# A change to a kernel

A Trainium2 kernel in raw Bass. Each change is traced through the code before it is run; then its result is given, and at the end why.

## The inputs

From the reference program:

~~~python
kernel_name = 'mk_adj_resnorm_d2_adj_r2_02f29c'
~~~

The reference program's inputs, by name, type and shape:

~~~text
x: float32 [4096, 256]
adj: float32 [4096, 4096]
L0_gnn_W: float32 [256, 256]
L0_gnn_b: float32 [256]
L1_gnn_ptr: int32 [33]
L1_gnn_Wq: float32 [256, 256]
L1_gnn_bq: float32 [256]
L1_gnn_Wk: float32 [256, 256]
L1_gnn_bk: float32 [256]
L1_gnn_Wv: float32 [256, 256]
L1_gnn_bv: float32 [256]
~~~

## The kernel

This version passes the check below. Parts that the changes do not touch are left out, as marked.

~~~python
import concourse.bass as bass
from concourse import mybir
from contextlib import ExitStack
def gnn_then_graph_attention(nc, x, adj, W0, b0, ptr, Wq, bq, Wk, bk, Wv, bv, out):
    F32, F32R, BF16, I32 = mybir.dt.float32, mybir.dt.float32r, mybir.dt.bfloat16, mybir.dt.int32
    ALU, ACT, AX = mybir.AluOpType, mybir.ActivationFunctionType, mybir.AxisListType
    P = 128
    N, F = x.shape
    NPTR = ptr.shape[0]
    GRAPH = 2048 // (NPTR - 1)
    KT = F // P
    RT = N // P
    ST = 8
    NS = RT // ST
    CW = 512
    NC = N // CW
    JT = CW // P
    SLOTS = 4
    DT = (NPTR - 1) * GRAPH // P
    DN = N - DT * P
# ... lines 21 to 23 left out
    SCALE = float(F) ** -0.5
    EPS = 1e-5
    OUTSIDE = 1e30
# ... lines 27 to 29 left out
    x_tiles = x.rearrange("(t p) f -> p t f", p=P)
# ... lines 31 to 38 left out
    def outside_count(s, n):
        return sum(has_outside(a, b) for a in range(NS) for b in range(NC) if (a, b) <= (s, n))
    ctx = ExitStack()
    with ctx:
        def sem(name):
            return ctx.enter_context(nc.semaphore(name))
        def tensors(stack):
            return lambda name, shape, dt: stack.enter_context(nc.sbuf_tensor(name, shape, dt))
        sb = tensors(ctx)
        y = sb("y", [P, RT, F], F32)
        ident = sb("ident", [P, P], F32)
        identb = sb("identb", [P, P], BF16)
        zerob = sb("zerob", [P, CW], BF16)
        degp = sb("degp", [P, RT, NS], F32)
        deg = sb("deg", [P, RT], F32)
        rdeg = sb("rdeg", [P, RT], F32)
        least = sb("least", [P, RT, NC], F32)
        zpart = sb("zpart", [P, RT, NC], F32)
        ebias = sb("ebias", [P, SLOTS, ST], F32)
        g_hi = sb("g_hi", [P, KT, F], F32R)
        g_lo = sb("g_lo", [P, KT, F], F32R)
        wv_hi = sb("wv_hi", [P, KT, F + 2], F32R)
        wv_lo = sb("wv_lo", [P, KT, F + 2], F32R)
# ... lines 62 to 67 stand in the diff
        sb1 = tensors(layer1)
        hid = sb1("hid", [P, RT, 2 * F], F32R)
        adjb = sb1("adjb", [P, SLOTS, ST, CW], F32)
        anat = sb1("anat", [P, 2, ST, CW], BF16)
        at = sb1("at", [P, JT, ST * P], F32R)
        layer1.close()
        early = ExitStack()
# ... lines 75 to 87 stand in the diff
        bq_in, bk_in, bb_in = vecs[:, 0:2], vecs[:, 2:4], vecs[:, 4:6]
        ptr_f, ptr_d = vecs[0:NPTR, 6:7], vecs[0:NPTR, 7:8]
# ... lines 90 to 95 stand in the diff
        xd_lo = sbr("xd_lo", [P, KT, DN], F32R)
        vd = sbr("vd", [P, DN // P, 2 * F], F32R)
        td_hi = sbr("td_hi", [P, KT, 2 * P], F32R)
        td_lo = sbr("td_lo", [P, KT, 2 * P], F32R)
        res = sbr("res", [P, 4, F], F32)
        fin = sbr("fin", [P, 4, F], F32)
        ts_hi = sbr("ts_hi", [P, KT, 2 * P], F32R)
        ts_lo = sbr("ts_lo", [P, KT, 2 * P], F32R)
        xs_again = sbr("xs_again", [P, DT, F], F32)
        adjd = sbr("adjd", [P, 2, DN], F32)
        ptd_hi = sbr("ptd_hi", [P, 2, CW], F32R)
        ptd_lo = sbr("ptd_lo", [P, 2, CW], F32R)
        sadj = sbr("sadj", [P, 2, P], F32)
# ... lines 109 to 120 stand in the diff
        vs_lo = sbr("vs_lo", [P, 2, F], F32R)
        sp_ = sbr("sp_", [P, 2, P], F32)
        pts_hi = sbr("pts_hi", [P, 2 * P], F32R)
        pts_lo = sbr("pts_lo", [P, 2 * P], F32R)
        rs = sbr("rs", [P, 2, F], F32)
        a_fill = sbr("a_fill", [P, 4096 - 4 * KT * P - 4 * F - 2 * P - 4 * P - 2 * F], F32)
# ... lines 127 to 172 left out
        x_loaded = [sem(f"x_loaded{q}") for q in range(4)]
        w0_loaded = sem("w0_loaded")
        w0_hi_ready = sem("w0_hi_ready")
        w0_split = sem("w0_split")
        xt_done = sem("xt_done")
        xt_hi_ready = sem("xt_hi_ready")
        xt_lo_ready = sem("xt_lo_ready")
        hid_done = sem("hid_done")
        hsum_ready = sem("hsum_ready")
        hid_hi_ready = sem("hid_hi_ready")
        hid_lo_ready = sem("hid_lo_ready")
        slot_loaded = [sem(f"slot_loaded{q}") for q in range(SLOTS)]
        a_ready = sem("a_ready")
        a_used = sem("a_used")
        t_done = sem("t_done")
        at_ready = [sem(f"at_ready{j}") for j in range(JT)]
        mm_done = sem("mm_done")
        acc_free = sem("acc_free")
# ... lines 191 to 193 left out
        deg_ready = sem("deg_ready")
# ... lines 195 to 227 left out
        weights_loaded = sem("weights_loaded")
        ones_ready = sem("ones_ready")
        weights_sums = sem("weights_sums")
        weights_products = sem("weights_products")
        weights_hi = sem("weights_hi")
        weights_split = sem("weights_split")
        ptr_step = sem("ptr_step")
        ptr_far = sem("ptr_far")
        branch_ready = sem("branch_ready")
# ... lines 237 to 240 left out
        outside_done = sem("outside_done")
        again_loaded = sem("again_loaded")
        small_again_loaded = sem("small_again_loaded")
        consts_ready = sem("consts_ready")
        cross_ready = sem("cross_ready")
        d_res = sem("d_res")
# ... lines 247 to 253 stand in the diff
        vd_ps = sem("vd_ps")
        vd_hi_ready = sem("vd_hi_ready")
        vd_lo_ready = sem("vd_lo_ready")
# ... lines 257 to 309 left out
        def hid_bank(g, q):
            return 4 + 2 * (g % 2) + q // 2, (q % 2) * F
# ... lines 312 to 316 left out
        def small_stat(name, u=None):
            at_ = 32 + 2 * ("mx", "t", "m", "bias", "dm", "out", "zs", "z", "rz").index(name)
            return tiny[:, at_:at_ + 2] if u is None else tiny[:, at_ + u:at_ + u + 1]
        rstd_d, shift_d = tiny[:, 50:66], tiny[:, 66:82]
        rstd_s, shift_s = tiny[:, 82:84], tiny[:, 84:86]
        rstd_r, shift_r = tiny[:, 86:90], tiny[:, 90:94]
        scratch = [[tiny[:, 94 + 12 * par + 4 * q:98 + 12 * par + 4 * q] for q in range(3)] for par in range(2)]
# ... lines 324 to 332 stand in the diff
                sp.dma_start(bq_in, bq.rearrange("(k p) -> p k", p=P)).then_inc(weights_loaded, 16)
# ... lines 334 to 341 stand in the diff
                    if k >= SLOTS:
                        before = divmod(k - SLOTS, NC)
                        sp.wait_ge(a_ready, k - SLOTS + 1)
                        if has_outside(*before):
                            sp.wait_ge(outside_done, outside_count(*before))
                    if k == SLOTS - 1:
                        sp.wait_ge(weights_split, 2)
                        sp.wait_ge(branch_ready, 1)
                    sp.dma_start(adjb[:, n % SLOTS], adj_chunks[BLOCKS[s], column_chunk(s, n)]).then_inc(slot_loaded[n % SLOTS], 16)
            sp.wait_ge(branch_ready, 1)
# ... lines 352 to 358 stand in the diff
                sp.dma_start(xs_again[:], x_tiles[:, 0:DT, :]).then_inc(small_again_loaded, 16)
                sp.wait_ge(outside_done, outside_all)
                def load_dense(i, e):
                    sp.dma_start(adjd[:, e, :], adj_rows[i + DT, :, DT * P:N]).then_inc(adjd_loaded[e], 16)
# ... lines 363 to 388 left out
            with sp.Else():
                sp.wait_ge(mm_done, JT * NC * NS)
                sp.dma_start(xre[:], x_tiles).then_inc(xre_loaded, 16)
# ... lines 392 to 398 left out
                sp.dma_start(gbv[:, 0:F], bv[None, :].to_broadcast((P, F))).then_inc(g_loaded, 16)
                sp.dma_start(ptri[0:NPTR, :], ptr[:, None]).then_inc(g_loaded, 16)
# ... lines 401 to 408 left out
        def _(pool):
            nc.gpsimd.memset(ident[:], 0.0).then_inc(ident_zeroed, 1)
            nc.gpsimd.memset(zerob[:], 0.0).then_inc(ident_zeroed, 1)
            nc.gpsimd.memset(ones_in, 1.0).then_inc(ones_ready, 1)
            nc.gpsimd.iota(ptr_want, pattern=[[0, 1]], base=0, channel_multiplier=GRAPH).then_inc(ones_ready, 1)
            pool.wait_ge(ident_zeroed, 2)
            nc.gpsimd.affine_select(out=ident[:], in_=ident[:], compare_op=ALU.not_equal, fill=1.0, base=0,
# ... lines 416 to 421 stand in the diff
                    for h in range(2):
                        rows, w = slice(h * GRAPH, (h + 1) * GRAPH), adjb[h * GRAPH:(h + 1) * GRAPH, n]
                        for q in range(JT):
                            last = nc.gpsimd.memset(w[:, JT * n + q, q * P + h * GRAPH:q * P + (h + 1) * GRAPH], OUTSIDE)
                    last.then_inc(masked, 1)
# ... lines 427 to 441 stand in the diff
                    step = [6 * group]
                    def link(ins):
# ... lines 444 to 457 left out
                    tt(shift, mean, rstd, ALU.mult).then_inc(ready, 1)
                def mask_small(m):
# ... lines 460 to 462 left out
                    nc.gpsimd.tensor_tensor(sadjm[:], sadj[:], cross[:], ALU.add).then_inc(sadj_masked, 1)
                for g in range(DG):
# ... lines 465 to 470 stand in the diff
                nc.gpsimd.memset(fin[:, 0, 0:1], 0.0).then_inc(normed, 4)
                nc.gpsimd.memset(fin[:, 1, 0:1], 0.0).then_inc(fin_free, 1)
                def results_std(m, group, par):
                    pool.wait_ge(bn_ready, 4 * m + 4)
                    reciprocal_std(group, par, 4, bn[:, 18:22, :], rstd_r, shift_r, rstd_ready)
# ... lines 476 to 487 left out
            with pool.Else():
                pool.wait_ge(xn_ready, RT)
                nc.gpsimd.memset(ones[:], 1.0).then_inc(g_ones, 1)
                nc.gpsimd.iota(iota[0:NPTR, :], pattern=[[1, N]], base=0, channel_multiplier=0).then_inc(g_iota, 1)
        @block.tensor
        def _(pe):
# ... lines 494 to 501 left out
            def transpose_x(g):
                if g % 2 == 0:
                    pe.wait_ge(x_loaded[g // 2], 16)
                if g >= 2:
                    pe.wait_ge(xt_lo_ready, 2 * (g - 1))
                for k in range(KT):
                    for q in range(4):
                        last = nc.tensor.transpose(ps[:, 2 * (g % 2) + k, q * P:(q + 1) * P],
                                                   y[:, 4 * g + q, k * P:(k + 1) * P], ident[:])
                    last.then_inc(xt_done, 1)
            def hidden(g):
                if g == 0:
# ... lines 514 to 520 stand in the diff
                            lambda xt, k: xt[:, g % 2, k, q * P:(q + 1) * P],
                            lambda w, k: w[:, k, :]).then_inc(hid_done, 1)
# ... lines 523 to 557 stand in the diff
                    last = nc.tensor.transpose(ps[:, 4 + j, :].bitcast(BF16)[:, t * P:(t + 1) * P],
                                               anat[:, par, t, j * P:(j + 1) * P], identb[:])
                last.then_inc(t_done, 1)
            def products(k, c, j):
                pe.wait_ge(at_ready[j], k + 1)
                for t in range(ST):
# ... lines 564 to 572 left out
            def chunk(s, n, par, ahead=True):
                for j in range(JT):
                    products(NC * s + n, column_chunk(s, n), j)
                    if ahead:
# ... lines 577 to 583 stand in the diff
                    chunk(s, n + 1, 1)
                pe.wait_ge(acc_free, 4 * (s + 1))
                clear_sums()
            with pe.Fori(0, NC - 2, 2) as n:
                chunk(NS - 1, n, 0)
                chunk(NS - 1, n + 1, 1)
            chunk(NS - 1, NC - 2, 0)
            chunk(NS - 1, NC - 1, 1, ahead=False)
# ... lines 592 to 600 stand in the diff
                        for q in range(4):
                            last = nc.tensor.transpose(ps[:, 4 + 2 * (g % 2) + k, q * P:(q + 1) * P],
                                                       y[:, DT + 4 * g + q, k * P:(k + 1) * P], ident[:])
# ... lines 604 to 618 left out
                def dense_scores(m, e, first):
                    pe.wait_ge(t_lo, m + 1)
                    for c in range(DC):
# ... lines 622 to 628 left out
                        if first and not e:
                            pe.wait_ge(vd_free, DT - 3 + c)
# ... lines 631 to 684 left out
                def small_pv(m):
                    pe.wait_ge(spt_lo, m + 1)
                    for u in range(2):
                        cols = slice(u * P, (u + 1) * P)
# ... lines 689 to 706 left out
                def body(m, first=False, last=False):
# ... lines 708 to 719 left out
                            pe.wait_ge(res_s, 2 * m)
                        dense_t(m + 1)
# ... lines 722 to 730 stand in the diff
                transpose_dense(3)
                dense_value(2)
# ... lines 733 to 742 left out
            with pe.Else():
# ... lines 744 to 747 left out
                pe.wait_ge(acc_free, 4 * NS)
# ... lines 749 to 788 left out
                with pe.Fori(0, RT) as i:
# ... lines 790 to 802 left out
                    for c in range(NC):
                        for q in range(JT):
                            j = JT * c + q
                            last = nc.tensor.transpose(ps[:, c, q * P:(q + 1) * P], sc[:, j * P:(j + 1) * P], ident[:])
# ... lines 807 to 809 left out
                        last = nc.tensor.matmul(ps[:, 0, 0:F], pT[:, j, :], v[:, j, 0:F], start=(j == 0), stop=(j == RT - 1))
                    last.then_inc(g_o_ps, 1)
# ... lines 812 to 818 stand in the diff
                for k in range(KT):
                    act.wait_ge(xt_done, 2 * g + k + 1)
                    if g >= 2:
# ... lines 822 to 838 stand in the diff
                if k >= 1:
                    act.wait_ge(mm_done, JT * (k - 1) + j + 1)
                nc.scalar.activation(at[:, j, :], ps[:, 4 + j, :].bitcast(BF16), ACT.Copy,
                                     accum_out=degp[:, JT * column_chunk(s, n) + j, s:s + 1]).then_inc(at_ready[j], 1)
            def outside(s, n, tiles):
                if not has_outside(s, n):
                    return
                if tiles[0] == 0:
                    act.wait_ge(ebias_ready, outside_count(s, n))
                for t in tiles:
                    row = ST * BLOCKS[s] + t
                    w = adjb[:, n % SLOTS, t, :]
                    last = nc.scalar.activation(w, w, ACT.Exp, scale=2 * NEG,
                                                bias=ebias[:, n % SLOTS, t:t + 1], accum_out=zpart[:, row, n:n + 1])
                if tiles[-1] == ST - 1:
                    last.then_inc(outside_done, 1)
            def take_sums(s):
                act.wait_ge(mm_done, JT * NC * (s + 1))
                row = ST * BLOCKS[s]
                for b in (0, 2):
                    nc.scalar.copy(y[:, row + 2 * b:row + 2 * b + 2, :],
                                   ps[:, b, :].rearrange("p (t f) -> p t f", f=F)).then_inc(acc_free, 1)
            act.wait_ge(hid_done, RT)
# ... lines 862 to 876 left out
            with act.If(flag == 0):
                def normalise_dense(g):
                    act.wait_ge(d_rstd, g + 1)
                    for q in range(4):
                        t = 4 * g + q
                        nc.scalar.activation(y[:, DT + t, :], y[:, DT + t, :], ACT.Identity, scale=rstd_d[:, t:t + 1],
                                             bias=shift_d[:, t:t + 1]).then_inc(d_x, 1)
                def split_dense(g):
                    for k in range(KT):
                        act.wait_ge(xd_ps, 2 * g + k + 1)
                        nc.scalar.copy(xd_hi[:, k, g * CW:(g + 1) * CW], ps[:, 4 + 2 * (g % 2) + k, :]).then_inc(xd_hi_ready, 1)
# ... lines 888 to 901 left out
                def exp_dense(i, e, c):
                    if c == 0:
                        act.wait_ge(max_step, 3 * i + 3)
                    cols = scd[:, e, c * CW:(c + 1) * CW]
# ... lines 906 to 944 left out
                def body(m, first=False, last=False):
# ... lines 946 to 950 left out
                    nc.scalar.copy(xst_hi[:], ps[:, 0, :].rearrange("p (k w) -> p k w", k=KT)).then_inc(xst_hi_ready, 1)
# ... lines 952 to 969 left out
                    exp_outside(2 * m + 1, 1)
                    pt_split(2 * m, 2)
# ... lines 972 to 986 stand in the diff
                split_dense(3)
                value_dense(2)
# ... lines 989 to 998 left out
            with act.Else():
# ... lines 1000 to 1009 left out
                nc.scalar.mul(gbv[:, F:F + 1], ps[:, 4, 4:5], SCALE).then_inc(g_wsb, 1)
                for g in range(RT // 4):
                    for k in range(KT):
                        act.wait_ge(g_xt_ps, 2 * g + k + 1)
                        nc.scalar.copy(xT[:, k, g * CW:(g + 1) * CW], ps[:, k, :]).then_inc(g_xt, 1)
                with act.Fori(0, RT) as i:
# ... lines 1016 to 1021 left out
                    for c in range(NC):
                        act.wait_ge(g_pt_ps, NC * i + c + 1)
                        nc.scalar.copy(pT[:, JT * c:JT * (c + 1), :], ps[:, c, :].rearrange("p (t w) -> p t w", w=P)).then_inc(g_pt, 1)
                    act.wait_ge(g_var, i + 1)
                    nc.scalar.activation(stat[:, 5:6], stat[:, 4:5], ACT.Sqrt).then_inc(g_std, 1)
# ... lines 1027 to 1033 stand in the diff
                    if g >= 2:
# ... lines 1035 to 1081 stand in the diff
            def outside(s, n):
                if not has_outside(s, n):
                    return
                if BLOCKS[s] < 2 and n < 2:
                    dve.wait_ge(masked, 2 * (s - BLOCKS.index(0)) + n + 1)
                rows = slice(ST * BLOCKS[s], ST * (BLOCKS[s] + 1))
                nc.vector.tensor_reduce(least[:, rows, n], adjb[:, n % SLOTS], AX.X, ALU.min).then_inc(least_ready, 1)
                dve.wait_ge(least_ready, outside_count(s, n))
                nc.vector.tensor_scalar(ebias[:, n % SLOTS, :], least[:, rows, n], -2 * NEG, None, ALU.mult).then_inc(ebias_ready, 1)
            def evacuate(s, n):
                k, j = NC * s + n, JT - 1
                dve.wait_ge(t_done, JT * k + j + 1)
                if k >= 1:
                    dve.wait_ge(mm_done, JT * (k - 1) + j + 1)
                nc.vector.tensor_scalar(at[:, j, :], ps[:, 4 + j, :].bitcast(BF16), 1.0, None, ALU.mult, ALU.add,
                                        accum_out=degp[:, JT * column_chunk(s, n) + j, s:s + 1]).then_inc(at_ready[j], 1)
            def take_sums(s):
                dve.wait_ge(mm_done, JT * NC * (s + 1))
                row = ST * BLOCKS[s]
# ... lines 1101 to 1107 stand in the diff
                    k = NC * s + n
                    if k >= 2:
# ... lines 1110 to 1125 stand in the diff
                stt, tt, ts = nc.vector.scalar_tensor_tensor, nc.vector.tensor_tensor, nc.vector.tensor_scalar
                def dense_residual(g):
                    for q in range(4):
                        t = DT + 4 * g + q
                        stt(y[:, t, :], y[:, t, :], rdeg[:, t:t + 1], again[:, 4 * g + q, :], ALU.mult, ALU.add).then_inc(d_res, 1)
                    for q in range(4):
# ... lines 1132 to 1137 stand in the diff
                        cols = slice(g * CW, (g + 1) * CW)
                        tt(xd_lo[:, k, cols], ps[:, 4 + 2 * (g % 2) + k, :], xd_hi[:, k, cols].bitcast(F32),
                           ALU.subtract).then_inc(xd_lo_ready, 1)
                def value_dense(g):
                    for q in range(4):
# ... lines 1143 to 1145 left out
                        tt(cd[:, t:t + 1], ps[:, q, F:F + 1], bqbk[:], ALU.add).then_inc(vd_free, 1)
# ... lines 1147 to 1152 left out
                def make_scores(i, e, m, between=None):
                    dve.wait_ge(adjd_loaded[e], 16 * m + 16)
                    for c in range(DC):
                        cols = slice(c * CW, (c + 1) * CW)
# ... lines 1157 to 1165 left out
                    nc.vector.reduce_max(dense_stat(e, "mx"), dense_stat(e, "mx4"), AX.X).then_inc(max_step, 1)
                    dve.wait_ge(max_step, 3 * i + 1)
                    ts(dense_stat(e, "m"), dense_stat(e, "mx"), c_i, mout[:, bass.ds(i + DT, 1)], ALU.add, ALU.max).then_inc(max_step, 1)
# ... lines 1169 to 1237 left out
                def finish_small(m):
# ... lines 1239 to 1246 left out
                    for u in range(2):
                        stt(res[:, 2 + u, :], bvs[:], small_stat("zs", u), ps[:, 7, u * F:(u + 1) * F], ALU.mult, ALU.add).then_inc(res_s, 1)
                    dve.wait_ge(sz_step, 3 * m + 3)
                    dve.wait_ge(xs_kept, 2 * m + 2)
                    for u in range(2):
                        dve.wait_ge(res_s, 2 * m + u + 1)
                        stt(res[:, 2 + u, :], res[:, 2 + u, :], small_stat("rz", u), y[:, 2 * m + u, :], ALU.mult, ALU.add).then_inc(so_step, 1)
                def body(m, first=False, last=False):
# ... lines 1255 to 1275 left out
                    if not last:
                        small_residual(m + 1)
                    split_pt(2 * m, 3)
# ... lines 1279 to 1298 stand in the diff
                value_dense(1)
                split_dense(3)
                dve.wait_ge(mout_exp, 1)
                tt(zpart[:], zpart[:], least[:], ALU.mult).then_inc(mout_step, 1)
                dve.wait_ge(mout_step, 4)
                nc.vector.reduce_sum(zout, zpart[:], AX.X).then_inc(mout_step, 1)
# ... lines 1305 to 1307 left out
                dve.wait_ge(vd_free, DT)
# ... lines 1309 to 1315 left out
                    split_pt(2 * PAIRS - 1, c)
                finish_dense(2 * PAIRS - 1, 1)
# ... lines 1318 to 1323 stand in the diff
                with dve.Fori(0, RT) as t:
                    nc.vector.scalar_tensor_tensor(y[:, t, :], y[:, t, :], rdeg[:, bass.ds(t, 1)], xre[:, t, :],
                                                   ALU.mult, ALU.add).then_inc(y_raw, 1)
# ... lines 1327 to 1332 left out
                nc.vector.tensor_tensor(mean, bst[:, :, 1], bst[:, :, 4], ALU.add).then_inc(ln, 1)
# ... lines 1334 to 1336 left out
                nc.vector.scalar_tensor_tensor(d, d, 0.25, d, ALU.mult, ALU.mult).then_inc(ln, 1)
                dve.wait_ge(ln, 2)
                nc.vector.tensor_tensor(var, d, m2, ALU.add).then_inc(ln, 1)
                dve.wait_ge(std_ready, 1)
                nc.vector.reciprocal(rsd, sd).then_inc(ln, 1)
                dve.wait_ge(ln, 4)
                nc.vector.tensor_tensor(rsd, rsd, var, ALU.mult).then_inc(ln, 1)
                dve.wait_ge(ln, 5)
                nc.vector.tensor_tensor(rsd, rsd, sd, ALU.add).then_inc(ln, 1)
                dve.wait_ge(ln, 6)
                nc.vector.tensor_scalar(rsd, rsd, 0.5, None, ALU.mult).then_inc(ln, 1)
                dve.wait_ge(ln, 7)
                nc.vector.reciprocal(rsd, rsd).then_inc(ln, 1)
                dve.wait_ge(ln, 8)
                with dve.Fori(0, RT) as t:
                    nc.vector.tensor_scalar(y[:, t, :], y[:, t, :], lnt[:, 4, bass.ds(t, 1)], lnt[:, 5, bass.ds(t, 1)],
                                            ALU.subtract, ALU.mult).then_inc(xn_ready, 1)
# ... lines 1354 to 1376 left out
                with dve.Fori(0, RT) as i:
# ... lines 1378 to 1384 left out
                    for c in range(NC):
                        cols = slice(c * CW, (c + 1) * CW)
# ... lines 1387 to 1425 left out
~~~

## The check

Each version is built for the chip and then run in the instruction-level simulator with its race detector on. The run must end, and the outputs must be finite and agree with the reference within bounds. A version can fail by a data race, a semaphore race, a deadlock, NaN or inf, wrong values, a read of memory that it has not written, or a refusal by the build. The simulator fills memory that was never written with NaN and refuses most reads of bytes that still belong to an earlier tile.

## Change 1, to the kernel above

~~~diff
--- before.py
+++ after.py
@@ -62,6 +62,11 @@
         gv = sb("gv", [P, KT], F32)
         bqbk = sb("bqbk", [P, 1], F32)
         bvs = sb("bvs", [P, F], F32)
+        bn = sb("bn", [P, 16 + 2 + 4, 6], F32)
+        tiny = sb("tiny", [P, 128], F32)
+        rowc = sb("rowc", [P, 128], F32)
+        consts = sb("consts", [P, 5, 4], F32)
+        settled = sb("settled", [P, 4], F32)
         irregular = sb("irregular", [1, 1], I32)
         ps = ctx.enter_context(nc.psum_tensor("ps", [P, 8, 512], F32))
         layer1 = ExitStack()
@@ -75,13 +80,12 @@
         sbe = tensors(early)
         sbe("hid_", [P, RT, 2 * F], F32R)
         sbe("adjb_", [P, SLOTS, ST, CW], F32)
+        sbe("anat_", [P, ST, CW], BF16)
+        hsum = sbe("hsum", [P, 4, F], F32)
+        w0_hi = sbe("w0_hi", [P, KT, F], F32R)
+        w0_lo = sbe("w0_lo", [P, KT, F], F32R)
         xT_hi = sbe("xT_hi", [P, 2, KT, 4 * P], F32R)
         xT_lo = sbe("xT_lo", [P, 2, KT, 4 * P], F32R)
-        hsum = sbe("hsum", [P, 4, F], F32)
-        w0f = sbe("w0f", [P, KT, F], F32)
-        w0_hi = sbe("w0_hi", [P, KT, F], F32R)
-        w0_lo = sbe("w0_lo", [P, KT, F], F32R)
-        b0b = sbe("b0b", [P, F], F32)
         early.close()
         wq_in, wk_in, wv_in = (adjb[:, 3, q, :].rearrange("p (k f) -> p k f", k=KT) for q in range(3))
         vecs = adjb[:, 3, 3, :]
@@ -90,6 +94,8 @@
         ptr_in, ptr_want = vecs[0:NPTR, 8:9].bitcast(I32), vecs[0:NPTR, 9:10].bitcast(I32)
         ones_in = adjb[:, 3, 4, 0:P]
         wcols = adjb[:, 3, 5, 0:8]
+        b0b = adjb[:, 3, 6, 0:F]
+        w0f = adjb[:, 3, 7, :].rearrange("p (k f) -> p k f", k=KT)
         regular = ExitStack()
         sbr = tensors(regular)
         xd_hi = sbr("xd_hi", [P, KT, DN], F32R)
@@ -109,12 +115,7 @@
         sadjm = sbr("sadjm", [P, 2, P], F32)
         cross = sbr("cross", [P, 2, P], F32)
         xs = sbr("xs", [P, 2, F], F32)
-        bn = sbr("bn", [P, 16 + 2 + 4, 6], F32)
-        tiny = sbr("tiny", [P, 128], F32)
-        rowc = sbr("rowc", [P, 128], F32)
-        consts = sbr("consts", [P, 5, 4], F32)
-        settled = sbr("settled", [P, 4], F32)
-        regular_fill = sbr("regular_fill", [P, (2 * ST * CW - 2 * DN - 4 * CW - 6 * P - 2 * F - 132 - 2 * 128 - 24)], F32)
+        regular_fill = sbr("regular_fill", [P, 2 * ST * CW - 2 * DN - 4 * CW - 6 * P - 2 * F], F32)
         xst_hi = sbr("xst_hi", [P, KT, 2 * P], F32R)
         xst_lo = sbr("xst_lo", [P, KT, 2 * P], F32R)
         vs_hi = sbr("vs_hi", [P, 2, F], F32R)
@@ -247,7 +248,9 @@
         d_bn = sem("d_bn")
         pool_step = sem("pool_step")
         d_rstd = sem("d_rstd")
+        d_x_first = sem("d_x_first")
         d_x = sem("d_x")
+        small_deg_ready = sem("small_deg_ready")
         xd_ps = sem("xd_ps")
         xd_hi_ready = sem("xd_hi_ready")
         xd_lo_ready = sem("xd_lo_ready")
@@ -324,9 +327,10 @@
         mout, zout, cd, cs, lowest = rowc[:, 0:RT], rowc[:, RT:2 * RT], rowc[:, 64:80], rowc[:, 80:82], rowc[:, 96:96 + RT]
         @block.sync
         def _(sp):
-            sp.dma_start(w0f[:], W0.rearrange("(k p) f -> p k f", p=P)).then_inc(w0_loaded, 16)
-            sp.dma_start(b0b[:], b0[None, :].to_broadcast((P, F))).then_inc(w0_loaded, 16)
-            sp.dma_start(y[:, 0:ST, :], x_tiles[:, 0:ST, :]).then_inc(x_loaded[0], 16)
+            sp.dma_start(w0f, W0.rearrange("(k p) f -> p k f", p=P)).then_inc(w0_loaded, 16)
+            sp.dma_start(b0b, b0[None, :].to_broadcast((P, F))).then_inc(w0_loaded, 16)
+            for q in range(4):
+                sp.dma_start(y[:, ST * q:ST * (q + 1), :], x_tiles[:, ST * q:ST * (q + 1), :]).then_inc(x_loaded[q], 16)
             for w, dram in ((wq_in, Wq), (wk_in, Wk), (wv_in, Wv)):
                 sp.dma_start(w, dram.rearrange("(k p) f -> p k f", p=P)).then_inc(weights_loaded, 16)
             with nc.allow_non_contiguous_dma("short columns"):
@@ -334,8 +338,6 @@
                 sp.dma_start(bk_in, bk.rearrange("(k p) -> p k", p=P)).then_inc(weights_loaded, 16)
                 sp.dma_start(ptr_in, ptr[:, None]).then_inc(weights_loaded, 16)
             sp.dma_start(bvs[:], bv[None, :].to_broadcast((P, F))).then_inc(weights_loaded, 16)
-            for q in range(1, 4):
-                sp.dma_start(y[:, ST * q:ST * (q + 1), :], x_tiles[:, ST * q:ST * (q + 1), :]).then_inc(x_loaded[q], 16)
             for s in range(NS):
                 for n in range(NC):
                     k = NC * s + n
@@ -352,7 +354,6 @@
             flag = sp.value_load(irregular[0:1, 0:1], min_val=0, max_val=1)
             with sp.If(flag == 0):
                 outside_all = outside_count(NS - 1, NC - 1)
-                sp.wait_ge(a_ready, NC * NS)
                 sp.wait_ge(outside_done, outside_all - 3)
                 sp.dma_start(again, x_tiles[:, DT:RT, :]).then_inc(again_loaded, 16)
                 sp.wait_ge(outside_done, outside_all - 2)
@@ -416,6 +417,11 @@
                                     pattern=[[-1, P]], channel_multiplier=1).then_inc(ident_ready, 1)
             nc.gpsimd.memset(least[:], OUTSIDE).then_inc(outside_cleared, 1)
             nc.gpsimd.memset(zpart[:], 0.0).then_inc(outside_cleared, 1)
+            for q, value in enumerate((float(F // 4) ** 0.5, F * EPS, float(F) ** 0.5, -0.5)):
+                last = nc.gpsimd.memset(consts[:, q, :], value)
+            last.then_inc(consts_ready, 1)
+            pool.wait_ge(slot_loaded[0], 16)
+            nc.gpsimd.tensor_scalar(anat[:, 0], adjb[:, 0], 0.0, None, ALU.not_equal).then_inc(a_ready, 1)
             for s in (BLOCKS.index(0), BLOCKS.index(1)):
                 for n in range(2):
                     pool.wait_ge(a_ready, NC * s + n + 1)
@@ -427,15 +433,7 @@
             pool.wait_ge(branch_ready, 1)
             flag = pool.value_load(irregular[0:1, 0:1], min_val=0, max_val=1)
             with pool.If(flag == 0):
-                pool.wait_ge(a_ready, NC * NS)
-                pool.wait_ge(outside_done, outside_count(NS - 1, NC - 1))
-                for q, value in enumerate((float(F // 4) ** 0.5, F * EPS, float(F) ** 0.5, -0.5)):
-                    nc.gpsimd.memset(consts[:, q, :], value)
-                nc.gpsimd.memset(cross[:], 0.0).then_inc(consts_ready, 1)
                 pool.wait_ge(consts_ready, 1)
-                nc.gpsimd.memset(cross[0:GRAPH, :, GRAPH:P], -OUTSIDE)
-                nc.gpsimd.memset(cross[GRAPH:P, :, 0:GRAPH], -OUTSIDE).then_inc(cross_ready, 1)
-                pool.wait_ge(cross_ready, 1)
                 half_d, f_eps, root_f, minus_half = (consts[:, q, :] for q in range(4))
                 def reciprocal_std(group, par, n, stats, rstd, shift, ready):
                     d, v, mean = (q[:, 0:n] for q in scratch[par])
@@ -465,6 +463,12 @@
                     pool.wait_ge(d_bn, 4 * g + 4)
                     reciprocal_std(g, g % 2, 4, bn[:, 4 * g:4 * g + 4, :], rstd_d[:, 4 * g:4 * g + 4],
                                    shift_d[:, 4 * g:4 * g + 4], d_rstd)
+                pool.wait_ge(outside_done, outside_count(NS - 1, NC - 1))
+                nc.gpsimd.memset(cross[:], 0.0).then_inc(cross_ready, 1)
+                pool.wait_ge(cross_ready, 1)
+                nc.gpsimd.memset(cross[0:GRAPH, :, GRAPH:P], -OUTSIDE)
+                nc.gpsimd.memset(cross[GRAPH:P, :, 0:GRAPH], -OUTSIDE).then_inc(cross_ready, 1)
+                pool.wait_ge(cross_ready, 2)
                 pool.wait_ge(rs_bn, 2)
                 reciprocal_std(DG, 0, 2, bn[:, 16:18, :], rstd_s, shift_s, rs_rstd)
                 mask_small(0)
@@ -514,7 +518,7 @@
                     pe.wait_ge(w0_split, 2)
                 pe.wait_ge(xt_lo_ready, 2 * (g + 1))
                 if g >= 2:
-                    pe.wait_ge(hsum_ready, 4 * (g - 1))
+                    pe.wait_ge(hsum_ready, 2 * (g - 1))
                 for q in range(4):
                     bank, col = hid_bank(g, q)
                     product(ps[:, bank, col:col + F], hi_lo_passes(((xT_hi, xT_lo), (w0_hi, w0_lo))),
@@ -523,35 +527,33 @@
             def weights():
                 pe.wait_ge(weights_loaded, 16 * 7)
                 pe.wait_ge(ones_ready, 2)
+                pe.wait_ge(xt_lo_ready, KT * RT // 4)
                 pe.wait_ge(weights_products, 1)
                 for m in range(KT):
                     cols = slice(m * P, (m + 1) * P)
                     for k in range(KT):
-                        nc.tensor.matmul(ps[:, 6, m * F:(m + 1) * F], wq_in[:, k, cols], wk_in[:, k, :],
+                        nc.tensor.matmul(ps[:, 0, m * F:(m + 1) * F], wq_in[:, k, cols], wk_in[:, k, :],
                                          start=(k == 0), stop=(k == KT - 1))
                     for k in range(KT):
-                        nc.tensor.transpose(ps[:, 7, m * F + k * P:m * F + (k + 1) * P], wv_in[:, k, cols], ident[:])
+                        nc.tensor.transpose(ps[:, 1, m * F + k * P:m * F + (k + 1) * P], wv_in[:, k, cols], ident[:])
                 for m in range(KT):
                     cols = slice(m * P, (m + 1) * P)
                     for col, w, b in ((m, wk_in, bq_in), (KT + m, wq_in, bk_in)):
                         for k in range(KT):
-                            nc.tensor.matmul(ps[:, 3, col:col + 1], w[:, k, cols], b[:, k:k + 1],
+                            nc.tensor.matmul(ps[:, 2, col:col + 1], w[:, k, cols], b[:, k:k + 1],
                                              start=(k == 0), stop=(k == KT - 1))
                 for k in range(KT):
-                    nc.tensor.matmul(ps[:, 3, 4:5], ones_in, bb_in[:, k:k + 1], start=(k == 0), stop=(k == KT - 1))
+                    nc.tensor.matmul(ps[:, 2, 4:5], ones_in, bb_in[:, k:k + 1], start=(k == 0), stop=(k == KT - 1))
                 pe.wait_ge(ptr_far, 1)
-                nc.tensor.matmul(ps[0:1, 3, 5:6], ones_in[0:NPTR, 0:1], ptr_d, start=True, stop=True).then_inc(weights_sums, 1)
+                nc.tensor.matmul(ps[0:1, 2, 5:6], ones_in[0:NPTR, 0:1], ptr_d, start=True, stop=True).then_inc(weights_sums, 1)
             transpose_x(0)
-            weights()
             for g in range(RT // 4):
-                if g == 0:
-                    pe.wait_ge(weights_split, 2)
                 if g + 1 < RT // 4:
                     transpose_x(g + 1)
                 hidden(g)
+            weights()
             pe.wait_ge(identb_ready, 1)
-            pe.wait_ge(hsum_ready, RT)
-            pe.wait_ge(hid_lo_ready, RT)
+            pe.wait_ge(hsum_ready, RT // 2)
             def transposes(k, par, j):
                 pe.wait_ge(a_ready, k + 1)
                 for t in range(ST):
@@ -577,7 +579,9 @@
                         transposes(NC * s + n + 1, 1 - par, j)
             for j in range(JT):
                 transposes(0, 0, j)
+            pe.wait_ge(weights_split, 2)
             clear_sums()
+            pe.wait_ge(hid_lo_ready, RT // 2)
             with pe.Fori(0, NS - 1) as s:
                 with pe.Fori(0, NC, 2) as n:
                     chunk(s, n, 0)
@@ -592,9 +596,12 @@
             pe.wait_ge(branch_ready, 1)
             flag = pe.value_load(irregular[0:1, 0:1], min_val=0, max_val=1)
             with pe.If(flag == 0):
-                dense_x, dense_v = (xd_hi, xd_lo), None
+                dense_x = (xd_hi, xd_lo)
                 def transpose_dense(g):
-                    pe.wait_ge(d_x, 4 * g + 4)
+                    if g < 2:
+                        pe.wait_ge(d_x_first, 4 * g + 4)
+                    else:
+                        pe.wait_ge(d_x, 4 * g - 4)
                     for k in range(KT):
                         if g >= 2:
                             pe.wait_ge(xd_lo_ready, 2 * (g - 2) + k + 1)
@@ -722,9 +729,11 @@
                     small_scores(m)
                     attend(2 * m, 0, first=first, late=lambda: small_pt(m))
                     start_attend(2 * m + 1, 1)
-                pe.wait_ge(acc_free, 4 * NS)
+                for j in range(JT):
+                    pe.wait_ge(at_ready[j], NC * NS)
                 transpose_dense(0)
                 transpose_dense(1)
+                pe.wait_ge(acc_free, 4 * NS)
                 dense_value(0)
                 transpose_dense(2)
                 dense_value(1)
@@ -812,7 +821,7 @@
         @block.scalar
         def _(act):
             act.wait_ge(w0_loaded, 32)
-            nc.scalar.copy(w0_hi[:], w0f[:]).then_inc(w0_split, 1)
+            nc.scalar.copy(w0_hi[:], w0f).then_inc(w0_split, 1)
             act.wait_ge(ident_ready, 1)
             nc.scalar.copy(identb[:], ident[:]).then_inc(identb_ready, 1)
             def xt_hi(g):
@@ -822,17 +831,17 @@
                         act.wait_ge(hid_done, 4 * (g - 1))
                     nc.scalar.copy(xT_hi[:, g % 2, k, :], ps[:, 2 * (g % 2) + k, :]).then_inc(xt_hi_ready, 1)
             xt_hi(0)
-            act.wait_ge(weights_sums, 1)
-            nc.scalar.mul(g_hi[:], ps[:, 6, :].rearrange("p (k f) -> p k f", f=F), SCALE / 2)
-            nc.scalar.copy(wv_hi[:, :, 0:F], ps[:, 7, :].rearrange("p (k f) -> p k f", f=F))
-            nc.scalar.mul(wcols[:, 0:5], ps[:, 3, 0:5], SCALE).then_inc(weights_hi, 1)
             for g in range(RT // 4):
                 if g + 1 < RT // 4:
                     xt_hi(g + 1)
-                for q in range(4):
-                    t = 4 * g + q
-                    act.wait_ge(hsum_ready, t + 1)
-                    nc.scalar.copy(hid[:, t, 0:F], hsum[:, q, :]).then_inc(hid_hi_ready, 1)
+                for h in range(2):
+                    act.wait_ge(hsum_ready, 2 * g + h + 1)
+                    t = 4 * g + 2 * h
+                    nc.scalar.copy(hid[:, t:t + 2, 0:F], hsum[:, 2 * h:2 * h + 2, :]).then_inc(hid_hi_ready, 1)
+            act.wait_ge(weights_sums, 1)
+            nc.scalar.mul(g_hi[:], ps[:, 0, :].rearrange("p (k f) -> p k f", f=F), SCALE / 2)
+            nc.scalar.copy(wv_hi[:, :, 0:F], ps[:, 1, :].rearrange("p (k f) -> p k f", f=F))
+            nc.scalar.mul(wcols[:, 0:5], ps[:, 2, 0:5], SCALE).then_inc(weights_hi, 1)
             def evacuate(s, n, j):
                 k = NC * s + n
                 act.wait_ge(t_done, JT * k + j + 1)
@@ -972,15 +981,13 @@
                     small_exp(m)
                     pt_split(2 * m, 3)
                     small_pt_split(m)
-                normalise_dense(0)
-                normalise_dense(1)
+                split_dense(0)
                 take_sums(NS - 1)
+                split_dense(1)
+                normalise_dense(2)
+                normalise_dense(3)
                 act.wait_ge(mout_step, 3)
                 nc.scalar.activation(least[:], least[:], ACT.Exp, scale=2 * NEG).then_inc(mout_exp, 1)
-                split_dense(0)
-                normalise_dense(2)
-                split_dense(1)
-                normalise_dense(3)
                 value_dense(0)
                 split_dense(2)
                 value_dense(1)
@@ -1027,7 +1034,7 @@
         @block.vector
         def _(dve):
             dve.wait_ge(w0_split, 1)
-            nc.vector.tensor_tensor(w0_lo[:], w0f[:], w0_hi[:].bitcast(F32), ALU.subtract).then_inc(w0_split, 1)
+            nc.vector.tensor_tensor(w0_lo[:], w0f, w0_hi[:].bitcast(F32), ALU.subtract).then_inc(w0_split, 1)
             def xt_lo(g):
                 for k in range(KT):
                     dve.wait_ge(xt_hi_ready, 2 * g + k + 1)
@@ -1035,47 +1042,52 @@
                         dve.wait_ge(hid_done, 4 * (g - 1))
                     nc.vector.tensor_tensor(xT_lo[:, g % 2, k, :], ps[:, 2 * (g % 2) + k, :],
                                             xT_hi[:, g % 2, k, :].bitcast(F32), ALU.subtract).then_inc(xt_lo_ready, 1)
-            dve.wait_ge(weights_loaded, 16 * 7)
-            dve.wait_ge(ones_ready, 2)
-            nc.vector.tensor_tensor(bb_in, bq_in, bk_in, ALU.mult).then_inc(weights_products, 1)
-            nc.vector.tensor_copy(ptr_f, ptr_in).then_inc(ptr_step, 1)
-            nc.vector.tensor_copy(ptr_d, ptr_want).then_inc(ptr_step, 1)
-            dve.wait_ge(ptr_step, 2)
-            nc.vector.tensor_tensor(ptr_f, ptr_f, ptr_d, ALU.subtract).then_inc(ptr_step, 1)
-            dve.wait_ge(ptr_step, 3)
-            nc.vector.tensor_tensor(ptr_d, ptr_f, ptr_f, ALU.mult).then_inc(ptr_far, 1)
+            def weights_products_and_ptr():
+                dve.wait_ge(weights_loaded, 16 * 7)
+                dve.wait_ge(ones_ready, 2)
+                nc.vector.tensor_tensor(bb_in, bq_in, bk_in, ALU.mult).then_inc(weights_products, 1)
+                nc.vector.tensor_copy(ptr_f, ptr_in).then_inc(ptr_step, 1)
+                nc.vector.tensor_copy(ptr_d, ptr_want).then_inc(ptr_step, 1)
+                dve.wait_ge(ptr_step, 2)
+                nc.vector.tensor_tensor(ptr_f, ptr_f, ptr_d, ALU.subtract).then_inc(ptr_step, 1)
+                dve.wait_ge(ptr_step, 3)
+                nc.vector.tensor_tensor(ptr_d, ptr_f, ptr_f, ALU.mult).then_inc(ptr_far, 1)
             xt_lo(0)
+            for g in range(RT // 4):
+                if g + 1 < RT // 4:
+                    xt_lo(g + 1)
+                if g == 4:
+                    weights_products_and_ptr()
+                for h in range(2):
+                    bank, _ = hid_bank(g, 2 * h)
+                    dve.wait_ge(hid_done, 4 * g + 2 * h + 2)
+                    if g >= 1:
+                        dve.wait_ge(hid_lo_ready, 2 * g + h - 1)
+                    nc.vector.tensor_tensor(hsum[:, 2 * h:2 * h + 2, :], ps[:, bank, :].rearrange("p (t f) -> p t f", f=F),
+                                            b0b[:, None, :].to_broadcast((P, 2, F)), ALU.add).then_inc(hsum_ready, 1)
+                for h in range(2):
+                    t = 4 * g + 2 * h
+                    dve.wait_ge(hid_hi_ready, 2 * g + h + 1)
+                    nc.vector.tensor_tensor(hid[:, t:t + 2, F:2 * F], hsum[:, 2 * h:2 * h + 2, :],
+                                            hid[:, t:t + 2, 0:F].bitcast(F32), ALU.subtract).then_inc(hid_lo_ready, 1)
             dve.wait_ge(weights_hi, 1)
             for m in range(KT):
-                nc.vector.scalar_tensor_tensor(g_lo[:, m, :], ps[:, 6, m * F:(m + 1) * F], SCALE / 2,
+                nc.vector.scalar_tensor_tensor(g_lo[:, m, :], ps[:, 0, m * F:(m + 1) * F], SCALE / 2,
                                                g_hi[:, m, :].bitcast(F32), ALU.mult, ALU.subtract)
-                nc.vector.tensor_tensor(wv_lo[:, m, 0:F], ps[:, 7, m * F:(m + 1) * F], wv_hi[:, m, 0:F].bitcast(F32), ALU.subtract)
+                nc.vector.tensor_tensor(wv_lo[:, m, 0:F], ps[:, 1, m * F:(m + 1) * F], wv_hi[:, m, 0:F].bitcast(F32), ALU.subtract)
             nc.vector.memset(wv_hi[:, :, F + 1].bitcast(F32), 0.0)
             nc.vector.memset(wv_lo[:, :, F + 1].bitcast(F32), 0.0)
             nc.vector.tensor_scalar(gv[:], wcols[:, 0:KT], 0.5, None, ALU.mult)
             nc.vector.tensor_scalar(bqbk[:], wcols[:, 4:5], 1.0, None, ALU.mult)
-            nc.vector.tensor_scalar(irregular[:], ps[0:1, 3, 5:6], 1.0, None, ALU.min).then_inc(branch_ready, 1)
+            nc.vector.tensor_scalar(irregular[:], ps[0:1, 2, 5:6], 1.0, None, ALU.min).then_inc(branch_ready, 1)
             nc.vector.tensor_copy(wv_hi[:, :, F], wcols[:, KT:2 * KT]).then_inc(weights_split, 1)
             dve.wait_ge(weights_split, 1)
             nc.vector.tensor_tensor(wv_lo[:, :, F], wcols[:, KT:2 * KT], wv_hi[:, :, F].bitcast(F32), ALU.subtract).then_inc(weights_split, 1)
-            for g in range(RT // 4):
-                if g + 1 < RT // 4:
-                    xt_lo(g + 1)
-                for q in range(4):
-                    t = 4 * g + q
-                    bank, col = hid_bank(g, q)
-                    dve.wait_ge(hid_done, 4 * g + q // 2 * 2 + 2)
-                    if g >= 1:
-                        dve.wait_ge(hid_lo_ready, t - 3)
-                    nc.vector.tensor_tensor(hsum[:, q, :], ps[:, bank, col:col + F], b0b[:], ALU.add).then_inc(hsum_ready, 1)
-                for q in range(4):
-                    t = 4 * g + q
-                    dve.wait_ge(hid_hi_ready, t + 1)
-                    nc.vector.tensor_tensor(hid[:, t, F:2 * F], hsum[:, q, :], hid[:, t, 0:F].bitcast(F32),
-                                            ALU.subtract).then_inc(hid_lo_ready, 1)
             def make_a(s, n):
                 k = NC * s + n
                 dve.wait_ge(slot_loaded[n % SLOTS], 16 * (k // SLOTS + 1))
+                if k == 1:
+                    dve.wait_ge(a_ready, 1)
                 if k >= 2:
                     dve.wait_ge(t_done, JT * (k - 1))
                 nc.vector.tensor_scalar(anat[:, n % 2], adjb[:, n % SLOTS], 0.0, None, ALU.not_equal).then_inc(a_ready, 1)
@@ -1101,7 +1113,6 @@
                 for b in (1, 3):
                     nc.vector.tensor_copy(y[:, row + 2 * b:row + 2 * b + 2, :],
                                           ps[:, b, :].rearrange("p (t f) -> p t f", f=F)).then_inc(acc_free, 1)
-            dve.wait_ge(hid_done, RT)
             dve.wait_ge(outside_cleared, 2)
             for s in range(NS):
                 for n in range(NC):
@@ -1110,16 +1121,9 @@
                         evacuate(*divmod(k - 2, NC))
                     if s >= 1 and n == 2:
                         take_sums(s - 1)
-                    make_a(s, n)
+                    if k >= 1:
+                        make_a(s, n)
                     outside(s, n)
-            evacuate(NS - 1, NC - 2)
-            evacuate(NS - 1, NC - 1)
-            for j in range(JT):
-                dve.wait_ge(at_ready[j], NC * NS)
-            nc.vector.reduce_sum(deg[:], degp[:], AX.X).then_inc(deg_ready, 1)
-            dve.wait_ge(deg_ready, 1)
-            nc.vector.reciprocal(rdeg[:], deg[:]).then_inc(deg_ready, 1)
-            dve.wait_ge(deg_ready, 2)
             dve.wait_ge(branch_ready, 1)
             flag = dve.value_load(irregular[0:1, 0:1], min_val=0, max_val=1)
             with dve.If(flag == 0):
@@ -1132,6 +1136,12 @@
                         t = 4 * g + q
                         dve.wait_ge(d_res, t + 1)
                         nc.vector.bn_stats(bn[:, t, :], y[:, DT + t, :]).then_inc(d_bn, 1)
+                def normalise_dense(g):
+                    dve.wait_ge(d_rstd, g + 1)
+                    for q in range(4):
+                        t = 4 * g + q
+                        ts(y[:, DT + t, :], y[:, DT + t, :], rstd_d[:, t:t + 1], shift_d[:, t:t + 1],
+                           ALU.mult, ALU.add).then_inc(d_x_first, 1)
                 def split_dense(g):
                     for k in range(KT):
                         dve.wait_ge(xd_hi_ready, 2 * g + k + 1)
@@ -1279,20 +1289,35 @@
                     small_split_pt(m)
                     sums_dense(2 * m, 0)
                     finish_dense(2 * m, 0)
+                for j in range(JT):
+                    dve.wait_ge(at_ready[j], NC * NS - 2)
+                nc.vector.reduce_sum(deg[:, DT:RT], degp[:, DT:RT, :], AX.X).then_inc(deg_ready, 1)
+                dve.wait_ge(deg_ready, 1)
+                nc.vector.reciprocal(rdeg[:, DT:RT], deg[:, DT:RT]).then_inc(deg_ready, 1)
+                dve.wait_ge(deg_ready, 2)
                 dve.wait_ge(again_loaded, 16)
-                dve.wait_ge(consts_ready, 1)
+                evacuate(NS - 1, NC - 2)
                 dense_residual(0)
                 dense_residual(1)
+                normalise_dense(0)
+                evacuate(NS - 1, NC - 1)
+                dense_residual(2)
+                normalise_dense(1)
+                dense_residual(3)
+                split_dense(0)
+                take_sums(NS - 1)
+                split_dense(1)
                 nc.vector.tensor_reduce(lowest, least[:], AX.X, ALU.min).then_inc(mout_step, 1)
                 dve.wait_ge(mout_step, 1)
                 ts(mout, lowest, 2 * NEG, None, ALU.mult).then_inc(mout_step, 1)
                 tt(least[:], least[:], lowest[:, :, None].to_broadcast((P, RT, NC)), ALU.subtract).then_inc(mout_step, 1)
-                take_sums(NS - 1)
-                split_dense(0)
-                dense_residual(2)
-                split_dense(1)
-                dense_residual(3)
                 dve.wait_ge(acc_free, 4 * NS)
+                for j in range(JT):
+                    dve.wait_ge(at_ready[j], NC * NS)
+                nc.vector.reduce_sum(deg[:, 0:DT], degp[:, 0:DT, :], AX.X).then_inc(small_deg_ready, 1)
+                dve.wait_ge(small_deg_ready, 1)
+                nc.vector.reciprocal(rdeg[:, 0:DT], deg[:, 0:DT]).then_inc(small_deg_ready, 1)
+                dve.wait_ge(small_deg_ready, 2)
                 value_dense(0)
                 split_dense(2)
                 small_residual(0, first=True)
@@ -1318,6 +1343,14 @@
                 finish_small(PAIRS - 1)
                 results_stats(PAIRS - 1)
             with dve.Else():
+                evacuate(NS - 1, NC - 2)
+                evacuate(NS - 1, NC - 1)
+                for j in range(JT):
+                    dve.wait_ge(at_ready[j], NC * NS)
+                nc.vector.reduce_sum(deg[:], degp[:], AX.X).then_inc(deg_ready, 1)
+                dve.wait_ge(deg_ready, 1)
+                nc.vector.reciprocal(rdeg[:], deg[:]).then_inc(deg_ready, 1)
+                dve.wait_ge(deg_ready, 2)
                 take_sums(NS - 1)
                 dve.wait_ge(acc_free, 4 * NS)
                 dve.wait_ge(xre_loaded, 16)
~~~

### Trace

**1. Hunks in order.**
- Tiles: `bn`, `tiny`, `rowc`, `consts`, `settled` move to permanent space.
- `early`: gains `anat_`; `hsum`, `w0_hi`, `w0_lo` now precede `xT_hi`, `xT_lo`. `b0b`, `w0f` become rows 6 and 7 of `adjb` slot 3. `regular_fill` is resized.
- Semaphores `d_x_first`, `small_deg_ready` added.
- SP: all x loads ahead of the Wq, Wk and Wv loads; one `a_ready` wait removed.
- Pool: constants early, first `anat[:, 0]` on Pool, `cross` later.
- PE: `weights()` after the hidden loop, in banks 0 to 2; hidden counts halved; dense transposes before `acc_free`.
- ACT, DVE: pairs of hidden tiles, weight split later, first two dense normalisations on DVE, last two evacuations inside the branch, degrees in two halves.

**2. Space.** KT = 2 gives F = 256; the `tiny` and `rowc` slices and the 16 dense tiles fit RT = 32, NC = 8, NS = 4, DT = 16. Layer 1 takes 64 + 64 + 16 + 16 KiB and `y` 32 KiB: 196608 bytes. From `ident` to `ebias`: 4736. The four split weights: 8224. `gv`, `bqbk`, `bvs`: 1036. The moved five: 528 + 512 + 512 + 80 + 16 = 1648. `irregular`: 4. The total is 212256. The Trainium skill's SBUF page leaves about 208 KiB, or 212992. Rounding the odd sizes to 32 bytes adds about 160, so it fits narrowly.

**3. Overlay of the early tiles.** `anat_` is 8 KiB, exactly `anat[:, 0]`. `hsum` 4 + `w0_hi` 2 + `w0_lo` 2 = 8 KiB, exactly `anat[:, 1]`. The xT pair is 16 KiB, exactly `at`. Pool's early write to `anat[:, 0]` hits none of the live tiles. `make_a` at k=1 overwrites `hsum` and w0: DVE has by then waited `hid_done` 4*7+2+2 = 32 (PE done with w0) and `hid_hi_ready` 16 (ACT done with `hsum`). The removed `hid_done, RT` wait is thus replaced.

**4. Slot 3.** `w0f` has 512 words, 2×256; `b0b` has 256. The reload at k=3 waits `weights_split` 2. The readers of `w0f` are covered by `w0_split`, those of `b0b` by `hsum_ready`, ACT's copies and `hid_hi_ready`, all ahead of that split. Rows 0 to 5 hold other data, so no collision.

**5. Hidden loop counts.** `hsum_ready`, `hid_hi_ready` and `hid_lo_ready` each reach 2*8 = 16 = RT//2. Trip g=2: PE waits `hsum_ready` 2, so group 0's banks 4 and 5 have been read. Trip g=1, h=0: DVE waits `hid_lo_ready` 1, freeing `hsum` pair 0. Trip g=7: `hid_lo_ready` 14 for h=1. Pair h uses bank 4+2*(g%2)+h, and `hid_done` 4g+2h+2 covers both columns. At g=4 the waits in `weights_products_and_ptr` are for DMAs, Pool and DVE's own `ptr_step`, so no cycle forms there.

**6. Weights in banks 0 to 2.** PE waits `xt_lo_ready` 16, the total, so the xT banks are read out. ACT reads after `weights_sums`; DVE after `weights_hi`. `clear_sums()` follows `weights_split` 2. The transposes of chunk 0 use banks 4 to 7 after `hsum_ready` 16. No two engines share a bank unordered here.

**7. Chunk 0 on Pool.** Pool waits `slot_loaded[0]` 16; DVE at k=1 waits `a_ready` 1 before its own increment. The second load of slot 0 follows `a_ready` 1, so Pool's wait cannot be met by it. DVE still calls `outside(0, 0)` without a slot wait. Is that a read racing the DMA? Only if `has_outside(0, 0)`. Its definition and `BLOCKS` are left out. `2 * (s - BLOCKS.index(0))`, and dense residuals ahead of the last `take_sums`, suggest the order 2, 3, 0, 1. The masks put chunk 2 first for block 1, and the degree split at count 30 fits a column order rotated by two per block. Block 2 would then begin at chunk 4, inside the dense graph, with nothing outside. The suspicion is not closed by a printed line but printed evidence speaks against it.

**8. Early dense degrees.** DVE waits `at_ready[j]` 30 = NC*NS-2. Under that rotation chunks 6 and 7 of the last block are columns 0 and 1, tiles 0 to 7, so `degp[:, DT:RT, :]` is final while ACT writes elsewhere. The small half waits for 32 and `small_deg_ready`.

**9. Deadlock in the branch.** DVE waits `again_loaded` before evacuating k=30. The DMA needs `outside_done` total-3, that is ACT's exponentials for k=28, whose `ebias` DVE issued in its loop. ACT's own tiles of k=31 need products (30,0..2), not DVE's tile. Then DVE evacuates k=30 (`t_done` 124, `mm_done` 120), normalises group 0 after Pool's `d_rstd` 1, and evacuates k=31 (`t_done` 128, `mm_done` 124). Pool in between needs only `d_bn`, `consts_ready` and its own `pool_step`. The order progresses.

**10. Dense transposes before `acc_free`.** They write banks 4 to 7 after every `at_ready` reached 32; sums stay in banks 0 to 3. ACT's `xd_hi` overlays `hid`; it waits `xd_ps`, and the tensor page states that matmuls complete in program order, so reads of `hid` have ended. PE waits `d_x_first` 4 and 8, then `d_x` 4 and 8; each semaphore gets 8. ACT: split 0, sums, split 1, normalise 2 and 3; DVE: split 0, sums, split 1, then `mout_step` 3, which ACT awaits after split 1. No cycle.

**11. Removed waits.** SP's `a_ready` 32 guarded adjacency slots. `outside_done` follows each chunk's DVE reads through `ebias_ready`, and `xs_again` lies on slot 1, released at total-2. The line defining `again` is left out; the total-3 threshold matches slot 0. DVE's dropped `consts_ready` guarded `bn` and `tiny`, now permanent. `xs` in slot 3 is written after `acc_free` 16, behind all of ACT's exponentials. `cross` waits for `outside_done` itself, and 1 then 2 are reached.

**12. Fill and operands.** `regular_fill` is 8192-4096-2048-768-512 = 768 words, so `xst_hi` still starts on `anat`. Pool's compare touches SBUF only. The DVE normalise uses two fp32 [P,1] scalars. The Else path retains both evacuations and the full degree sum.

**13. Weighing.** No certain fault was found. The riskiest access is DVE's `outside(0, 0)` on slot 0, closed only by the unseen `has_outside`; next is the write of `anat[:, 1]` over `hsum`, closed against ACT's reads by `dve.wait_ge(hid_hi_ready, 2 * g + h + 1)` and against DVE's own last reads by `dve.wait_ge(weights_split, 1)`. A pass is forecast, with a data race as the main alternative.

Verdict before the run: it passes the check (chance of passing: 77 in 100).

### Result

The version was refused by the build.

~~~text
AssertionError: tensor_scalar on nc.gpsimd: op0=not_equal and op1=bypass must each be one of bypass, add, subtract, mult, max, min, is_equal, is_gt, is_ge, is_le, is_lt, the Pool engine's TENSOR_SCALAR op set (neuron-cc: NCC_IXCG966 "Instruction engine check failed (Pool)"; a bit-vector op pair is a Vector-engine-only form there, NCC_IBIR766). not_equal and the bit-vector ops run on nc.vector.tensor_scalar; divide, pow, mod and abs_max on neither engine's tensor_scalar
  line 1456, in kernel: gnn_then_graph_attention(nc, *args, out)
  line 409, in gnn_then_graph_attention: @block.gpsimd
  line 424, in _: nc.gpsimd.tensor_scalar(anat[:, 0], adjb[:, 0], 0.0, None, ALU.not_equal).then_inc(a_ready, 1)
~~~

## Trying a fix

The message refuses `op0=not_equal` in a `tensor_scalar` on `nc.gpsimd`; `op1=bypass` is in the Pool set it lists. Line 424 is `nc.gpsimd.tensor_scalar(anat[:, 0], adjb[:, 0], 0.0, None, ALU.not_equal)`, which change 1 added when it moved chunk 0 from DVE's `make_a` to Pool. The same compare in `make_a` stays legal on `nc.vector`, and Pool's `affine_select` with `not_equal` was already in the passing version. A repair has to give 0 for a zero entry and 1 otherwise with listed ops only. Two `is_equal 0.0` in sequence do so: a zero becomes 1 and then 0, and any other number becomes 0 and then 1. Returning chunk 0 to DVE would undo the move, so Pool's line is the place.

~~~diff
--- before.py
+++ after.py
@@ -422,5 +422,5 @@
             last.then_inc(consts_ready, 1)
             pool.wait_ge(slot_loaded[0], 16)
-            nc.gpsimd.tensor_scalar(anat[:, 0], adjb[:, 0], 0.0, None, ALU.not_equal).then_inc(a_ready, 1)
+            nc.gpsimd.tensor_scalar(anat[:, 0], adjb[:, 0], 0.0, 0.0, ALU.is_equal, ALU.is_equal).then_inc(a_ready, 1)
             for s in (BLOCKS.index(0), BLOCKS.index(1)):
                 for n in range(2):
~~~

Both ops are now in the set that the message lists, and the operands, the waits and the single `a_ready` increment are unchanged, so no count or space total moves. The build stopped while it traced Pool, so the PE, ACT and DVE parts of the change remain unproved. The main risk is a hidden race, such as `outside(0, 0)` reading slot 0 without a slot wait, or an overlay reused too early. A pass is more likely than not. Chance of passing: 74 in 100.

The patched version failed with a data race.

~~~text
RaceCondition: Single-core race (core 0)
READ(adjb) without proper synchronization with prior op WRITE(adjb) that updates slot_loaded0 to 16, but this READ only waited on slot_loaded0 >= 0. The prior op is SDMA packets on HWDGE queue of SP (qSPDynamicHW) engines 0,1,2,3,4,5,6,7,8,9,10,11,12,13,14,15 (#13 on engine 0).
Prior Instruction I-65 :  SP DMACopy out=[dt.float32@adjb_set:[[16384, 128], [512, 8], [1, 512]]] in=[dt.float32@in_adj_set+8388608:[[4096, 128], [524288, 8], [1, 512]]] queue=qSPDynamicHW mode=Copy oob_is_err=True cce_op=AluOpType.bypass single_packet=False ant_dge_precooked=True  update:S[slot_loaded0]+=16
Current Instruction I-4505 : DVE TensorReduce wait:S[outside_cleared]>=2 out=[dt.float32@least_set+128:[[256, 128], [8, 8]]] in=[dt.float32@adjb_set:[[16384, 128], [512, 8], [1, 512]]] op=AluOpType.min axis=AxisListType.X  update:S[least_ready]++1
~~~

### A second try, on top of the first

The build refusal is gone, so the first cause was right; the run now shows another fault that it hid. Step 7 named this read and wrongly argued it away. I-65 is SP's first chunk load into slot 0, I-4505 the `tensor_reduce` in DVE's `outside(0, 0)`. Its 8388608 is 2048 rows of 4096, so block 2 starts at column 0 and has an outside part. Under `if k >= 1:` DVE skips `make_a(0, 0)` and its wait on `slot_loaded[0]`; only `outside_cleared` is waited for. The same reduce, through `ebias_ready`, also stands ahead of ACT's overwrite of slot 0, which `t_done` already holds behind Pool's compare. The read has to follow the load, and ACT's write the compare. Waiting for `a_ready` 1 supplies the first, and so would `slot_loaded[0]` alone.

~~~diff
--- before.py
+++ after.py
@@ -1124,4 +1124,6 @@
                     if k >= 1:
                         make_a(s, n)
+                    else:
+                        dve.wait_ge(a_ready, 1)
                     outside(s, n)
             dve.wait_ge(branch_ready, 1)
~~~

Pool increments `a_ready` after its own wait for `slot_loaded[0]`, so the reduce follows the load and ACT's write follows the compare. DVE makes every later `a_ready` increment itself, after this wait, so the count cannot race. Pool's compare needs only the early load of slot 0, so no cycle forms. What remains is a further hidden fault in the branch, for example in the overlays of slots 0 and 1 or the early degrees. Chance of passing: 80 in 100.

The patched version passed the check.

The run confirms that both patches together pass; the patched version was not run on a chip. The new wait cures the race, giving up only an overlap of DVE's reduce with Pool's compare; chunk 0 stays on Pool. The `if k == 1:` wait in `make_a` is now redundant and could go.

## Why change 1 failed

An engine's form of `tensor_scalar` has its own set of legal ops. The build's message states Pool's set, and `not_equal` is outside it. Before the change the compare was on `nc.vector`, where the op is legal.

The runs showed a second fault behind the refusal: a wait that leaves an engine with a moved instruction must be replaced for each later access on that engine that nothing else orders. Before the change `make_a(0, 0)` ran ahead of `outside(0, 0)` on DVE, and its slot wait and its place in DVE's order protected the reduce. After the move Pool holds that wait, and Pool's order gives DVE nothing until DVE waits for Pool's increment.

On a chip. The build refuses this version, so no program exists and nothing reaches a chip.

The trace in hindsight. Step 12 has the first gap: "Pool's compare touches SBUF only." It checked the memory and not the op, although the code showed the instruction changing engine. The only `not_equal` already on Pool in the printed lines is the `compare_op` of `affine_select`, a different instruction, so it gives no support. Nothing printed before the run lists Pool's set.

Step 7 asked the right question about `outside(0, 0)` and answered it wrongly. Its inference that block 2 begins at chunk 4 with nothing outside is false: the race report shows the reduce being run on a load from column 0. Its "printed evidence speaks against it" rested on `BLOCKS`, `has_outside` and a column order that are left out. A missing wait should have counted as a fault until a printed line closed it.

Step 8 builds on the same rotation by two per block, which the report refutes for block 2. The order in the last block, on which its early degrees depend, stands in left-out lines; the passing run reported no race or wrong value there.

Step 13's "No certain fault was found" and its forecast of a pass follow from these gaps, though it did name that access as the riskiest.

Step 2 holds: recounted, `ident` to `ebias` is 512 + 256 + 1024 + 512 + 128 + 128 + 1024 + 1024 + 128 = 4736, and the total of 212256 stands.

To carry over. When a change moves a `tensor_scalar` from the Vector engine to Pool, check each of its ops, not only its memory and semaphores, against Pool's own set: `not_equal` is not in it, while `is_equal` 0.0 applied twice gives the same result. When any instruction moves to another engine, also check which later accesses on the engine that it left relied on a wait that moved away with it.
